# A change to a kernel

A Trainium2 kernel in raw Bass. Each change is traced through the code before it is run; then its result is given, and at the end why.

## The inputs

The reference program's inputs, by name, type and shape:

~~~text
L0_attn_x: float32 [16, 256, 128]
L0_attn_w_attn: float32 [128, 384]
L0_attn_b_attn: float32 [384]
L0_attn_w_proj: float32 [128, 128]
L0_attn_b_proj: float32 [128]
L0_ffn_router_w: float32 [128, 8]
L0_ffn_router_b: float32 [8]
L0_ffn_w1: float32 [8, 128, 1024]
L0_ffn_b1: float32 [8, 1024]
L0_ffn_w2: float32 [8, 512, 128]
L0_ffn_b2: float32 [8, 128]
L1_attn_Wq: float32 [128, 128]
L1_attn_Wk: float32 [128, 128]
L1_attn_Wv: float32 [128, 128]
L1_attn_Wo: float32 [128, 128]
L1_attn_gn_weight: float32 [128]
L1_attn_gn_bias: float32 [128]
L1_ffn_wqkv: float32 [2, 128, 1536]
L1_ffn_q_scale: float32 [2, 64]
L1_ffn_k_scale: float32 [2, 64]
L1_ffn_wo: float32 [2, 512, 128]
L1_ffn_ln_g: float32 [2, 128]
L1_ffn_ln_b: float32 [2, 128]
L1_ffn_w1: float32 [2, 128, 682]
L1_ffn_b1: float32 [2, 682]
L1_ffn_w2: float32 [2, 341, 128]
L1_ffn_b2: float32 [2, 128]
~~~

## The kernel

This version passes the check below. Parts that the changes do not touch are left out, as marked.

~~~python
import numpy as np
from contextlib import ExitStack
from dataclasses import dataclass
from typing import Callable
import concourse.bass as bass
from concourse import mybir
F32 = mybir.dt.float32
BF16 = mybir.dt.bfloat16
ACT = mybir.ActivationFunctionType
ALU = mybir.AluOpType
AX = mybir.AxisListType
P = 128
B, T = 16, 256
N = B * T
MASKED = -1e30
LH, LD, WIN = 8, 64, 64
CH = LH // 2
# ... lines 18 to 68 left out
def is_first(u):
    return isinstance(u, int) and u == 0
def at_least(u, n):
    return not isinstance(u, int) or u >= n
def local_attention(nc, g, sem, room, layer, prev, turn=0, load_table=True):
    U = B * CH
    S0, B0, H0 = turn * U, turn * B, turn * 16 * B
    wq, wo, tab = g.l1_wqkv[layer], g.l1_wo[layer], g.l1_tab[layer]
    qk_ps, ss_ps, v_ps, ol, z_ps = g.bank[0], g.bank[1], g.bank[2][:, 0:T], g.bank[2][:, T:2 * T], g.bank[7][:, 0:T]
    s_ps, pt_ps = (g.bank[3], g.bank[4]), (g.bank[5], g.bank[6])
    sq, t1, t2, tS, t3, lnn, qk, v, hT = (room[x] for x in ("sq", "t1", "t2", "tS", "t3", "lnn", "qk", "v", "hT"))
    nm, ls, rl, pr, pt, oT = (room[x] for x in ("nm", "ls", "rl", "pr", "pt", "oT"))
    h_zero, proj_ready, sq_ready = sem("h_zero"), sem("proj_ready"), sem("sq_ready")
    h_there = [sem(f"h_there{k}") for k in range(2)]
    shuffled, ts_ready, summed, ss_ready, ln_ready = sem("shuffled"), sem("ts_ready"), sem("summed"), sem("ss_ready"), sem("ln_ready")
    rn_ready, qk_ready, s_ready, nm_ready, p_ready = sem("rn_ready"), sem("qk_ready"), sem("s_ready"), sem("nm_ready"), sem("p_ready")
    rl_ready, normed, pt_ready, pt_low, pt_high = sem("rl_ready"), sem("normed"), sem("pt_ready"), sem("pt_low"), sem("pt_high")
    vp_ready, v_ready, ol_ready, o_ready, wo_ready, z_ready = sem("vp_ready"), sem("v_ready"), sem("ol_ready"), sem("o_ready"), sem("wo_ready"), sem("z_ready")
    masked = sem("masked")
    mm = nc.tensor.matmul
    def tokens(x, b):
        return x[:, ds(b * T, T)] if not isinstance(b, int) else x[:, b * T:(b + 1) * T]
# ... lines 91 to 103 left out
    def tensor(pe):
        def body(i):
            for s, b, k, j in steps(i):
# ... lines 107 to 119 left out
                if runs(u, U):
                    c, of = (j - 1) % CH, k if j else 1 - k
# ... lines 122 to 209 left out
    def scalar(act):
        if load_table:
            act.preload_act_table_set(LN_EXP)
        def body(i):
            for s, b, k, j in steps(i):
                u = s - 3
                if runs(u, U):
# ... lines 217 to 219 left out
                    for h in range(2):
                        for t in range(2):
                            ins = act.activation(pr[:, (j - 3) % 2, h, t * P:(t + 1) * P], s_ps[h][:, t * P:(t + 1) * P], ACT.Exp,
                                                 bias=nm[:, (j - 3) % 2, h, t:t + 1], accum_out=ls[:, (j - 3) % 2, h, t:t + 1])
# ... lines 224 to 305 left out
    def there(eng, s):
        eng.wait_ge(z_ready, B0 + 2 * s + 2)
    def free(eng, bank):
        last = (shuffled, qk_ready, o_ready, p_ready, p_ready, pt_low, pt_high, z_ready)
        eng.wait_ge(last[bank], B0 + B if bank == 7 else S0 + U)
    return Stage(sync=sync, tensor=tensor, scalar=scalar, vector=vector, gpsimd=gpsimd, there=there, free=free)
def pair_order(pos):
    quadrant, lane = pos // 32, pos % 32
    return 16 * quadrant + np.where(lane < 16, lane, LD // 2 + lane - 16)
def constants():
# ... lines 316 to 361 left out
    q, n = np.arange(P)[:, None], np.arange(P)[None]
    own_first = np.where((q < WIN) & (n >= WIN), P + q - n, q - n)
    b["band_q"] = np.where((np.concatenate([q - n, own_first], 1) >= 0) & (np.concatenate([q - n, own_first], 1) <= WIN), 0, MASKED)
# ... lines 365 to 381 stand in the diff
        if feed is not None:
            feed.sync(sp)
        if load is not None:
            sp.dma_start(load[0], load[1]).then_inc(load[2], 16)
    def gpsimd(pool):
        if shift:
            pool.memset(dst[64:P, :].rearrange("p (b t) -> p b t", t=T)[:, :, 0:1], 0.0).then_inc(h_zero, 1)
            for s in range(U):
# ... lines 390 to 394 left out
                if s == 0:
                    pool.wait_ge(h_zero, shifted + 1)
                pool.tensor_copy(h[64:P, :, 1:T], z[64:P, :, 0:T - 1]).then_inc(h_ready, 1)
            pool.wait_ge(h_low, SH0 + U)
            pool.wait_ge(h_ready, SH0 + U)
    def tensor(pe):
        if feed is not None:
            feed.tensor(pe, 0)
        for s in range(U + 1):
            if feed is not None and s + 1 < U:
                feed.tensor(pe, s + 1)
            if s < U:
                if feed is not None:
                    feed.there(pe, s)
                elif shift:
                    pe.wait_ge(h_low, SH0 + s + 1)
                    pe.wait_ge(h_ready, SH0 + s + 1)
# ... lines 412 to 418 stand in the diff
            u = s - 1
# ... lines 420 to 429 stand in the diff
        for s in range(U + LAG):
            u = s - LAG
            if u >= 0:
                act.wait_ge(var_ready, S0 + u + 1)
                if u >= 2:
                    act.wait_ge(r_ready, S0 + u - 1)
# ... lines 436 to 449 stand in the diff
                feed.vector(dve, u)
        for u in range(U):
# ... lines 452 to 468 stand in the diff
            prev.free(eng, bank)
    return Stage(sync=sync, tensor=tensor, scalar=scalar, vector=vector, gpsimd=gpsimd, there=there, free=free)
def gated_ffn(nc, g, sem, room, layer, last, prev, turn=0):
    W = 2 * T
    U = N // W
    NC = len(HCH)
    S0 = turn * U
    w1, b1, w2, b2 = g.l1_w1[layer], g.l1_b1[layer], g.l1_w2[layer], g.l1_b2[layer]
    gl, y = room["gl"], room["y"]
    up_ready, gl_ready, y_ready, down_ready, z_ready, x_ready = (sem(x) for x in ("up_ready", "gl_ready", "y_ready", "down_ready", "z_ready", "x_ready"))
    up_bank = ((4, 5), (6, 7), (0, 1))
    down_bank = (2, 3)
    def part(x, s):
        return x[:, ds(s * W, W)] if not isinstance(s, int) else x[:, s * W:(s + 1) * W]
# ... lines 483 to 508 left out
    def scalar(act):
        def body(i):
            for j in range(2):
                s = 2 * i + j
                if runs(s, U):
                    for c, (c0, n) in enumerate(HCH):
                        act.wait_ge(up_ready, NC * S0 + NC * s + c + 1)
                        act.activation(gl[0:n, c, :], g.bank[up_bank[c][1]][0:n], ACT.Gelu, bias=b1[0:n, NC + c:NC + c + 1]).then_inc(gl_ready, 1)
# ... lines 517 to 535 left out
    def there(eng, s):
        eng.wait_ge(*((x_ready, turn // 2 * U + s + 1) if last else (z_ready, S0 + s + 1)))
    def free(eng, bank):
        if bank in down_bank:
            eng.wait_ge(z_ready, S0 + U - 1 + down_bank.index(bank))
        else:
            eng.wait_ge(y_ready, NC * S0 + NC * U)
    return Stage(sync=nothing, tensor=tensor, scalar=scalar, vector=vector, gpsimd=nothing, there=there, free=free)
def carve(space, shapes, at=0):
    room = {}
# ... lines 546 to 548 left out
        room[name] = space[:, at:at + n].rearrange(f"p ({' '.join(axes)}) -> p {' '.join(axes)}", **dict(zip(axes, dims)))
        at += n
    return room, at
def store(nc, g, x_out, stored, prev):
    W = 2 * T
# ... lines 554 to 559 left out
def layers(nc, g, begin, late, l0_tab, r1_tab, x_out, stored):
    W = 2 * T
    with ExitStack() as ctx:
        shared, held = {}, {}
        def of(kind):
            def named(x):
                if (kind, x) not in shared:
                    shared[kind, x] = ctx.enter_context(nc.semaphore(f"{kind}_{x}"))
                return shared[kind, x]
            return named
# ... lines 570 to 578 left out
        norm = dict(norm_sq=[4, W], norm_lnv=[2, W], norm_rstd=[4, W])
# ... lines 580 to 582 left out
        space = ctx.enter_context(nc.sbuf_tensor("space", [P, sum(int(np.prod(d)) for d in att.values())], F32))
        room, end = carve(space, att)
# ... lines 585 to 588 left out
        norm_room, at = carve(space, norm)
# ... lines 590 to 599 left out
        def half(prev, n, feed):
            out = [layer_norm(nc, g, of("norm"), room, g.x, g.z, g.center, g.mean, load=late if n == 0 else None, prev=prev, feed=feed,
                              load_table=(n == 0), turn=5 * n + 1)]
            for l in range(2):
                out.append(local_attention(nc, g, of("att"), room, l, out[-1], turn=2 * n + l, load_table=(l == 1)))
                out.append(layer_norm(nc, g, of("norm"), room, g.z, g.hn, g.center, g.mean, shift=True, gain=g.l1_gain[:, l:l + 1], bias=g.l1_bias[:, l:l + 1],
                                      prev=out[-1], load_table=False, turn=5 * n + 2 + l, shifted=2 * n + l, gained=3 * n + l))
# ... lines 607 to 622 stand in the diff
        stages.append(store(nc, g, x_out, stored, stages[-1]))
        in_one_block(nc, stages)
@dataclass
# ... lines 626 to 631 left out
def project_residual(nc, g, sem, w, bias, banks, prev, turn):
    W = 2 * T
    S0 = turn * (N // W)
    out_ready, x_ready = sem("out_ready"), sem("x_ready")
    def part(x, s):
        return x[:, s * W:(s + 1) * W]
    def tensor(pe, s):
# ... lines 639 to 643 left out
        nc.tensor.matmul(g.bank[banks[s % 2]], w, part(g.hn, s), start=True, stop=True).then_inc(out_ready, 1)
    def vector(dve, s):
        dve.wait_ge(out_ready, S0 + s + 1)
        if bias is None:
            dve.tensor_tensor(part(g.x, s), g.bank[banks[s % 2]], part(g.x, s), ALU.add).then_inc(x_ready, 1)
        else:
            dve.scalar_tensor_tensor(part(g.x, s), g.bank[banks[s % 2]], bias, part(g.x, s), ALU.add, ALU.add).then_inc(x_ready, 1)
    def there(eng, s):
        eng.wait_ge(x_ready, S0 + s + 1)
    def free(eng, bank):
        if bank in banks:
            eng.wait_ge(x_ready, S0 + N // W - 1 + banks.index(bank))
        else:
            prev.free(eng, bank)
    return Feed(sync=nothing, tensor=tensor, vector=vector, there=there, free=free)
# ... lines 659 to 665 stand in the diff
    s_ps = ((g.bank[2], g.bank[3]), (g.bank[4], g.bank[5]))
    s_pair = (g.bank_pair2, g.bank_pair4)
    pt_ps = (g.bank[6], g.bank[7])
    hT, xb, turn, qk, qz, vm, nm, ls, rl, pr = (room[x] for x in ("hT", "xb", "turn", "qk", "qz", "vm", "nm", "ls", "rl", "pr"))
    pt = g.z[:, 0:SLOTS * 2 * TRI].rearrange("p (s h n) -> p s h n", s=SLOTS, h=2)
    t1, t2 = (g.z[:, 8 * TRI + n * 2 * T:8 * TRI + (n + 1) * 2 * T] for n in range(2))
    names = ("v_zero", "h_ready", "proj_ready", "xb_ready", "vp_ready", "v_ready", "swapped", "turned", "qk_ready", "qz_ready",
             "s_ready", "nm_ready", "p_ready", "rl_ready", "normed", "pt_ready", "pt_low", "pt_high", "pv_ready", "out_ready")
    (v_zero, h_ready, proj_ready, xb_ready, vp_ready, v_ready, swapped, turned, qk_ready, qz_ready,
     s_ready, nm_ready, p_ready, rl_ready, normed, pt_ready, pt_low, pt_high, pv_ready, out_ready) = (sem(x) for x in names)
    mm = nc.tensor.matmul
    def tokens(x, b):
        return x[:, ds(b * T, T)] if not isinstance(b, int) else x[:, b * T:(b + 1) * T]
# ... lines 679 to 681 left out
                yield 2 * EACH * i + EACH * k + e, 2 * i + k, k, e
    def place(k, e, lag):
        n = (EACH * k + e - lag) % (2 * EACH)
# ... lines 685 to 708 stand in the diff
                    jj, bank = e // 2, s_ps[e % 2]
                    if e % 2 == 0:
                        pe.wait_ge(qz_ready, 4 * b + jj + 1)
                    if isinstance(s, int) and s < 2:
# ... lines 713 to 716 left out
                    for n in range(2):
                        mm(bank[n].rearrange("p (a n) -> p a n", a=4)[:, 0:4:2, :], g.ident[:, :], g.tri_q.unsqueeze(1).to_broadcast([P, 2, P]),
                           start=True, stop=False, skip_group_check=True)
                    for t, cols in ((0, slice(0, P)), (1, slice(P, TRI))):
                        for n in range(2):
                            q = 2 * (e % 2) + n
                            r = slice(32 * q, 32 * q + 32)
                            ins = mm(bank[n][:, cols], qz[r, k, jj, t * P:(t + 1) * P], qk[r, k, T:T + (t + 1) * P], start=False, stop=(t == 1), skip_group_check=True)
# ... lines 725 to 733 stand in the diff
                    pe.wait_ge(normed, u + 1)
                    if is_first(u):
                        prev.free(pe, 6)
# ... lines 737 to 745 left out
                if e % 2 and runs(u, U):
# ... lines 747 to 750 left out
                    if ee == 0:
                        pe.wait_ge(v_ready, b + 1)
# ... lines 753 to 756 left out
                    for q0, col, n, kt in ((0, 0, T, 0), (P, T, P, 1)):
                        for q in range(4):
                            cs = slice(32 * q, 32 * q + 32)
# ... lines 760 to 767 stand in the diff
            if at_least(b, 1):
                pool.wait_ge(vp_ready, b)
            if is_first(b):
                prev.there(pool, 0)
            if isinstance(b, int) and b == 1:
                prev.there(pool, B // 2 - 1)
            pool.tensor_copy(hT[:, :], tokens(g.hn, b)).then_inc(h_ready, 1)
            pool.wait_ge(h_ready, b + 1)
        def total(b, k):
            pool.wait_ge(turned, b + 1)
            if at_least(b, 2):
                pool.wait_ge(s_ready, EACH * (b - 1))
            pool.tensor_tensor(qk[:, k, :], t1[:, :], t2[:, :], ALU.add).then_inc(qk_ready, 1)
            pool.wait_ge(qk_ready, b + 1)
# ... lines 782 to 795 left out
        room_free(pool)
        pool.memset(vm, 0.0).then_inc(v_zero, 1)
        pool.wait_ge(v_zero, 1)
# ... lines 799 to 823 stand in the diff
                if runs(u, U):
                    kk, ee = place(k, e, 1)
# ... lines 826 to 828 left out
                    for t, (c0, c1) in enumerate(((0, P), (P, TRI))):
                        for h in range(2):
                            ins = act.activation(pr[:, ee % SLOTS, h, c0:c1], s_ps[ee % 2][h][:, c0:c1], ACT.Exp,
                                                 bias=nm[:, ee % 2, t, h:h + 1], accum_out=ls[:, ee % 2, t, h:h + 1])
# ... lines 833 to 841 stand in the diff
                u = s - 3
                if runs(u, U):
                    kk, ee = place(k, e, 3)
                    act.wait_ge(pt_ready, u + 1)
# ... lines 846 to 865 stand in the diff
                dve.wait_ge(s_ready, EACH * (b - 1))
            dve.tensor_scalar(qz[:, k, jj, :], qk[:, k, 0:T], g.own8[:, jj:jj + 1], None, ALU.mult).then_inc(qz_ready, 1)
        def body(i):
            for s, b, k, e in steps(i):
# ... lines 870 to 883 left out
                if runs(u, U):
                    kk, ee = place(k, e, 3)
                    dve.wait_ge(pt_ready, u + 1)
                    if at_least(u, 4):
                        dve.wait_ge(pv_ready, 4 * of(b, e, 3) + ee // 2 - 1)
                    dve.tensor_copy(pt[:, ee % SLOTS, 0, :], pt_ps[0][:, 0:TRI]).then_inc(pt_low, 1)
                if e == 0 and runs(b, B) and at_least(b, 1):
# ... lines 891 to 916 stand in the diff
    s_ps = g.bank[3:7]
    ol = (g.bank[2], g.bank[7])
    hT, turn, qk, kz, vm, vn, kt, st, t1, t2 = (room[x] for x in ("hT", "turn", "qk", "kz", "vm", "vn", "kt", "st", "t1", "t2"))
    pr = g.z[:, :].rearrange("p (r j q n) -> p r j q n", r=ROUNDS, j=2, q=4)
    names = ("v_zero", "h_ready", "proj_ready", "vp_ready", "v_ready", "turned", "t2_ready", "qk_ready", "kz_ready", "ktp_ready", "kt_ready",
             "stp_ready", "st_ready", "s_ready", "p_ready", "pv_ready", "ol_ready", "out_ready")
    (v_zero, h_ready, proj_ready, vp_ready, v_ready, turned, t2_ready, qk_ready, kz_ready, ktp_ready, kt_ready,
     stp_ready, st_ready, s_ready, p_ready, pv_ready, ol_ready, out_ready) = (sem(x) for x in names)
    mm = nc.tensor.matmul
    def tokens(x, b):
        return x[:, ds(b * T, T)] if not isinstance(b, int) else x[:, b * T:(b + 1) * T]
    def steps(i):
# ... lines 929 to 955 stand in the diff
            nc.tensor.transpose(kt_ps, qk[:, k, T:T + P], g.ident32).then_inc(ktp_ready, 1)
        def state(b):
            pe.wait_ge(kt_ready, b + 1)
            mm(st_ps, kt[:, :], vn[:, :], start=True, stop=True).then_inc(stp_ready, 1)
        def body(i):
            for s, b, k, r in steps(i):
                if r == 0 and runs(b, B):
                    keys_by_token(b, k)
                if runs(b, B):
# ... lines 965 to 970 left out
                    for jl in range(2):
                        for t in range(2):
                            cs = slice(jl * T + t * P, jl * T + (t + 1) * P)
                            for q in range(4):
                                rs = slice(32 * q, 32 * q + 32)
                                ins = mm(s_ps[q][:, cs], kz[rs, k, 2 * r + jl, t * P:(t + 1) * P], qk[rs, k, t * P:(t + 1) * P],
# ... lines 977 to 983 stand in the diff
                    if rr == 0:
                        pe.wait_ge(v_ready, bb + 1)
                        if isinstance(bb, int) and bb < 2:
# ... lines 987 to 989 left out
                    for jl in range(2):
                        jj = 2 * rr + jl
                        for t in range(2):
                            for q in range(4):
                                ins = mm(ol[kk][32 * q:32 * q + 32, t * P:(t + 1) * P], vm[:, kk, t, jj * P + 32 * q:jj * P + 32 * q + 32],
                                         pr[:, rr, jl, q, t * P:(t + 1) * P], start=(jj == 0 and t == 0), stop=False, skip_group_check=True)
                        ins.then_inc(pv_ready, 1)
                    if rr == 1:
                        pe.wait_ge(st_ready, bb + 1)
                        mm(ol[kk][:, P:T], st[:, kk, :], qk[:, kk, P:T], start=False, stop=True, skip_group_check=True).then_inc(ol_ready, 1)
# ... lines 1000 to 1009 stand in the diff
            if at_least(b, 1):
                pool.wait_ge(vp_ready, b)
            if is_first(b):
                prev.there(pool, 0)
            if isinstance(b, int) and b == 2:
                prev.there(pool, B // 2 - 1)
            pool.tensor_copy(hT[:, :], tokens(g.hn, b)).then_inc(h_ready, 1)
            pool.wait_ge(h_ready, b + 1)
        def rotate(b, k):
            pool.wait_ge(turned, b + 1)
            pool.tensor_tensor(t2[:, :], turn[:, :], tab[:, 1, :], ALU.mult).then_inc(t2_ready, 1)
            pool.wait_ge(t2_ready, b + 1)
            if at_least(b, 2):
                pool.wait_ge(ol_ready, b - 1)
            pool.tensor_tensor(qk[:, k, :], t1[:, :], t2[:, :], ALU.add).then_inc(qk_ready, 1)
            pool.wait_ge(qk_ready, b + 1)
        def body(i):
            for k in range(2):
                b = 2 * i + k
                if runs(b + 1, B):
                    carry(b + 1)
                    rotate(b + 1, 1 - k)
        room_free(pool)
        pool.memset(vm, 0.0).then_inc(v_zero, 1)
        pool.wait_ge(v_zero, 1)
# ... lines 1035 to 1050 stand in the diff
                act.wait_ge(s_ready, ROUNDS * (b - 1))
            act.activation(kz[:, k, jj, :], qk[:, k, T:2 * T], ACT.Copy, scale=g.own8[:, jj:jj + 1]).then_inc(kz_ready, 1)
        def keys_by_token(b):
# ... lines 1054 to 1056 left out
            act.activation(kt[:, :], kt_ps, ACT.Copy).then_inc(kt_ready, 1)
        def body(i):
            for s, b, k, r in steps(i):
                if r == 0:
                    if runs(b, B):
                        keys_by_token(b)
                    if runs(b - 1, B):
                        act.wait_ge(ol_ready, b)
                        act.activation(tokens(g.hn, b - 1), ol[1 - k][:, 0:T], ACT.Copy).then_inc(out_ready, 1)
                    if runs(b + 1, B):
# ... lines 1067 to 1085 stand in the diff
                dve.wait_ge(ol_ready, b - 1)
            dve.scalar_tensor_tensor(st[:, k, :], st_ps, float(SD), g.head_mean, ALU.mult, ALU.mult).then_inc(st_ready, 1)
        def body(i):
            for s, b, k, r in steps(i):
                if runs(b, B):
                    dve.wait_ge(s_ready, s + 1)
                    if at_least(s, 2):
                        dve.wait_ge(pv_ready, 2 * (s - 1))
                    for jl in range(2):
                        dve.tensor_tensor(pr[:, r, jl, :, :], g.bank_quad3[:, :, jl * T:(jl + 1) * T], g.tri_01.unsqueeze(1).to_broadcast([P, 4, T]), ALU.mult).then_inc(p_ready, 1)
# ... lines 1096 to 1105 stand in the diff
        last = {0: (turned, B), 1: (st_ready, B), 2: (out_ready, B), 7: (out_ready, B)}
        eng.wait_ge(*last.get(bank, (p_ready, 4 * B)))
    return Stage(sync=nothing, tensor=tensor, scalar=scalar, vector=vector, gpsimd=gpsimd, there=there, free=free)
# ... lines 1109 to 1112 left out
def norm_and_route(nc, g, sem, sb, turn, begin=None, feed=None):
    W = 2 * T
    U = N // W
    PER = W // P
    NB = 3
    GROUPS = ((0, 1), (1, 2), (2, 4), (4, 6), (6, 8))
# ... lines 1119 to 1121 left out
    S0, G0, ONE = (turn - 1) * U, (turn - 1) * len(GROUPS), turn - 1
    FED = (3, 6, 8)
    loads, spare_rows, arrived, rest_there = begin if begin is not None else (None, None, None, nothing)
    sq, lnv, rstd = sb("sq", [P, 4, W]), sb("lnv", [P, 2, W]), sb("rstd", [P, 4, W])
# ... lines 1126 to 1140 left out
    (c_ready, sq_ready, var_ready, ln_ready, r_ready, normed_ready, xt_ps, xt_ready, logits_ready, logged,
     onehot_ready, taken_ready, rank_ready, rank_read, place_ready, stop_ps, stop_ready, id_ready, step, table_ready) = (sem(x) for x in names)
    cb, vb = g.bank[0:NB], g.bank[NB:NB + 2]
    lg_ps, rank_ps = (g.bank[k][:, 0:MOST * EX].rearrange("p (t e) -> p t e", e=EX) for k in (5, 6))
    xt_bank = g.bank[7]
    def part(x, s):
        return x[:, s * W:(s + 1) * W]
# ... lines 1148 to 1155 left out
    def tensor(pe):
        mm = nc.tensor.matmul
        for s in range(U + 5):
# ... lines 1159 to 1202 left out
            if n is not None:
                t0, t1 = (PER * u for u in GROUPS[n])
# ... lines 1205 to 1241 left out
    def vector(dve):
# ... lines 1243 to 1247 left out
        def choose(n):
            u0, u1 = GROUPS[n]
            t0, t1 = PER * u0, PER * u1
# ... lines 1251 to 1266 left out
        def place(n):
            t0, t1 = (PER * u for u in GROUPS[n])
# ... lines 1269 to 1331 left out
    def there(eng, s):
        eng.wait_ge(table_ready, ONE + 1)
    return Stage(sync=sync, tensor=tensor, scalar=scalar, vector=vector, gpsimd=gpsimd, there=there, free=None)
def experts(nc, g, sem, turn, prev):
    WC = FH // P
    UP, DOWN = 2 * FH + 2 * WC, FH + P
    DEEP = 4
    S0 = (turn - 1) * BLOCKS
    sizes_of = (("xb", DEEP * (P + 1)), ("xT", 2 * P), ("sg", 2 * FH), ("y", 2 * FH), ("out", DEEP * P))
    room, at = {}, 0
    for name, n in sizes_of:
        room[name] = g.moe_room[:, at:at + n].rearrange("p (k c) -> p k c", k=DEEP if name in ("xb", "out") else 2)
        at += n
    xb, xT, sg, y, out = (room[name] for name, n in sizes_of)
    ids = g.moe_ids
    xb_ready = [sem(f"xb_ready{k}") for k in range(DEEP)]
# ... lines 1348 to 1385 left out
    def tensor(pe):
        mm = nc.tensor.matmul
# ... lines 1388 to 1433 left out
    def vector(dve):
        if turn == 1:
            dve.wait_ge(g.early_there, 16)
        for s in range(BLOCKS + 3):
# ... lines 1438 to 1444 left out
            if 0 <= u < BLOCKS:
# ... lines 1446 to 1451 left out
                for c in range(WC):
                    cs = slice(c * P, (c + 1) * P)
# ... lines 1454 to 1458 left out
    def there(eng, s):
        for u in range(BLOCKS - DEEP, BLOCKS):
            eng.wait_ge(*scattered(u))
    return Stage(sync=sync, tensor=tensor, scalar=scalar, vector=vector, gpsimd=gpsimd, there=there, free=None)
def collect(nc, g, sem, turn, prev):
    Q = TILES // 4
    S0 = (turn - 1) * Q
    banks = (6, 7)
    yt = g.z[:, :].rearrange("p (t c) -> p t c", t=TILES)
    turned, x_ready = sem("turned"), sem("x_ready")
# ... lines 1469 to 1484 left out
    def there(eng, q):
        eng.wait_ge(x_ready, S0 + q + 1)
    def free(eng, bank):
        if bank in banks:
            eng.wait_ge(x_ready, S0 + Q - 1 + banks.index(bank))
# ... lines 1490 to 1504 left out
COMMON = tuple(k for k in WEIGHTS if k not in EARLY + LATE)
# ... lines 1506 to 1511 left out
        cf, cb, wt = sb("cf", [P, sum(f.values())]), sb("cb", [P, sum(b.values())], BF16), sb("wt", [P, sum(sizes(COMMON).values())])
# ... lines 1513 to 1517 left out
        g.center = c32["center"]
        g.mean = c32["mean"]
# ... lines 1520 to 1527 left out
        g.before, g.ones16 = c16["before"], c16["ones16"]
# ... lines 1529 to 1561 left out
        g.bank = [psum[:, k, :] for k in range(8)]
        g.bank_pair2, g.bank_pair3, g.bank_pair4 = (psum[:, k:k + 2, :] for k in range(2, 5))
        g.bank_quad3 = psum[:, 3:7, :]
        g.x, g.z, g.hn = sb("x", [P, N]), sb("z", [P, N]), sb("hn", [P, N])
# ... lines 1566 to 1647 left out
    turned = np.arange(0, inner, LD)[:, None] + own[None, 0:LD]
    turned = turned.reshape(-1)
# ... lines 1650 to 1652 left out
        wl.append(np.stack([m.reshape(P, CH, P) for m in (q[:, turned], k[:, turned], v)], 1).reshape(P, -1))
# ... lines 1654 to 1684 left out
~~~

## The check

Each version is built for the chip and then run in the instruction-level simulator with its race detector on. The run must end, and the outputs must be finite and agree with the reference within bounds. A version can fail by a data race, a semaphore race, a deadlock, NaN or inf, wrong values, a read of memory that it has not written, or a refusal by the build. The simulator fills memory that was never written with NaN and refuses most reads of bytes that still belong to an earlier tile.

## Change 1, to the kernel above

~~~diff
--- before.py
+++ after.py
@@ -365,17 +365,21 @@
     f = {k: np.ascontiguousarray(v.reshape(P, -1), np.float32) for k, v in f.items()}
     b = {k: v.reshape(P, -1) for k, v in b.items()}
     return f, b
-def layer_norm(nc, g, sem, room, src, dst, center, mean, shift=False, gain=None, bias=None, load=None, prev=None, load_table=True, turn=0, shifted=0, gained=0, feed=None):
+def layer_norm(nc, g, sem, room, src, dst, center, mean, shift=False, gain=None, bias=None, load=None, prev=None, load_table=True, turn=0, shifted=0, gained=0, feed=None, banks=((0, 1, 2, 3), (4, 5)), early=None):
     W = 2 * T
     U = N // W
-    NB, VB = 4, 2
+    NB, VB = len(banks[0]), len(banks[1])
+    early = {} if early is None else early
     LAG = 2
     FED = 4
     S0, SH0, G0 = turn * U, shifted * U, gained * U
     sq, lnv, rstd = (room[x] for x in ("norm_sq", "norm_lnv", "norm_rstd"))
     h_zero, h_low, h_ready, c_ready, sq_ready = sem("h_zero"), sem("h_low"), sem("h_ready"), sem("c_ready"), sem("sq_ready")
     var_ready, ln_ready, r_ready, normed_ready, done = sem("var_ready"), sem("ln_ready"), sem("r_ready"), sem("normed_ready"), sem("done")
-    cb, vb = g.bank[0:NB], g.bank[NB:NB + VB]
+    cb, vb = ([g.bank[k] for k in ks] for ks in banks)
+    def meanwhile(engine, eng, s):
+        for start in early.get((engine, s), ()):
+            start(eng)
     def part(x, s):
         return x[:, s * W:(s + 1) * W]
     def sync(sp):
@@ -412,7 +416,7 @@
                 elif prev is not None:
                     prev.there(pe, s)
                 if s < NB and prev is not None:
-                    prev.free(pe, s)
+                    prev.free(pe, banks[0][s])
                 if s >= NB:
                     pe.wait_ge(normed_ready, S0 + s - NB + 1)
                 nc.tensor.matmul(cb[s % NB], center, part(dst if shift else src, s), start=True, stop=True).then_inc(c_ready, 1)
@@ -420,10 +424,11 @@
             if u >= 0:
                 pe.wait_ge(sq_ready, S0 + u + 1)
                 if u < VB and prev is not None:
-                    prev.free(pe, NB + u)
+                    prev.free(pe, banks[1][u])
                 if u >= VB:
                     pe.wait_ge(ln_ready, S0 + u - VB + 1)
-                nc.tensor.matmul(vb[u % VB], mean, sq[:, u % NB, :], start=True, stop=True).then_inc(var_ready, 1)
+                nc.tensor.matmul(vb[u % VB], mean, sq[:, u % 4, :], start=True, stop=True).then_inc(var_ready, 1)
+            meanwhile("tensor", pe, s)
     def scalar(act):
         if load_table:
             act.preload_act_table_set(LN_EXP)
@@ -436,14 +441,15 @@
                 act.activation(lnv[:, u % 2, :], vb[u % VB], ACT.Ln, bias=g.tiny[:, 2:3]).then_inc(ln_ready, 1)
             if s < U:
                 act.wait_ge(c_ready, S0 + s + 1)
-                if s >= NB:
-                    act.wait_ge(var_ready, S0 + s - NB + 1)
-                act.activation(sq[:, s % NB, :], cb[s % NB], ACT.Square).then_inc(sq_ready, 1)
+                if s >= 4:
+                    act.wait_ge(var_ready, S0 + s - 3)
+                act.activation(sq[:, s % 4, :], cb[s % NB], ACT.Square).then_inc(sq_ready, 1)
             if u >= 0:
                 act.wait_ge(ln_ready, S0 + u + 1)
-                if u >= NB:
-                    act.wait_ge(normed_ready, S0 + u - NB + 1)
-                act.activation(rstd[:, u % NB, :], lnv[:, u % 2, :], ACT.Exp, scale=-0.5).then_inc(r_ready, 1)
+                if u >= 4:
+                    act.wait_ge(normed_ready, S0 + u - 3)
+                act.activation(rstd[:, u % 4, :], lnv[:, u % 2, :], ACT.Exp, scale=-0.5).then_inc(r_ready, 1)
+            meanwhile("scalar", act, s)
     def vector(dve):
         if feed is not None:
             for u in range(FED):
@@ -452,17 +458,20 @@
             if feed is not None and u + FED < U:
                 feed.vector(dve, u + FED)
             dve.wait_ge(r_ready, S0 + u + 1)
-            dve.tensor_tensor(part(dst, u), cb[u % NB], rstd[:, u % NB, :], ALU.mult).then_inc(normed_ready, 1)
+            dve.tensor_tensor(part(dst, u), cb[u % NB], rstd[:, u % 4, :], ALU.mult).then_inc(normed_ready, 1)
             if gain is not None:
                 dve.wait_ge(normed_ready, S0 + u + 1)
                 dve.tensor_scalar(part(dst, u), part(dst, u), gain, bias, ALU.mult, ALU.add).then_inc(done, 1)
+            meanwhile("vector", dve, u)
     def there(eng, s):
         eng.wait_ge(*((normed_ready, S0 + s + 1) if gain is None else (done, G0 + s + 1)))
     def free(eng, bank):
-        if bank < NB:
-            eng.wait_ge(normed_ready, S0 + U - NB + bank + 1)
-        elif bank < NB + VB:
-            eng.wait_ge(ln_ready, S0 + U - NB - VB + bank + 1)
+        if bank in banks[0]:
+            last = max(u for u in range(U) if banks[0][u % NB] == bank)
+            eng.wait_ge(normed_ready, S0 + last + 1)
+        elif bank in banks[1]:
+            last = max(u for u in range(U) if banks[1][u % VB] == bank)
+            eng.wait_ge(ln_ready, S0 + last + 1)
         elif feed is not None:
             feed.free(eng, bank)
         elif prev is not None:
@@ -607,16 +616,19 @@
                 out.append(gated_ffn(nc, g, of("gated"), room, l, l == 1, out[-1], turn=2 * n + l))
             return out
         stages, collected = sparse(1, begin, None)
-        stages.append(layer_norm(nc, g, of("norm"), norm_room, g.x, g.hn, g.center, g.mean, prev=collected, feed=collected, turn=0))
+        early = {}
+        stages.append(layer_norm(nc, g, of("norm"), norm_room, g.x, g.hn, g.center, g.mean, prev=collected, feed=collected, turn=0,
+                                 banks=((1, 2, 3), (4, 5)), early=early))
         stages.append(small_head_softmax(nc, g, of("ss"), ss_room, g.l0_w.rearrange("p (n c) -> p n c", n=3), l0_tab, g.l0_qkv_b, stages[-1],
-                                         lambda pool: collected.there(pool, 0)))
+                                         lambda pool: collected.there(pool, 0), early))
         moved, collected2 = sparse(2, None, project_residual(nc, g, of("project"), g.l0_wp, g.l0_bp, (5, 6), stages[-1], 0))
         stages += moved
         stages += half(collected2, 0, collected2)
         attended = stages[-3]
-        stages.append(layer_norm(nc, g, of("norm"), room, g.x, g.hn, g.center, g.mean, prev=stages[-1], turn=4))
+        early = {}
+        stages.append(layer_norm(nc, g, of("norm"), room, g.x, g.hn, g.center, g.mean, prev=stages[-1], turn=4, banks=((2, 3, 6), (4, 5)), early=early))
         stages.append(retention(nc, g, of("ret"), re_room, g.r1_w.rearrange("p (n c) -> p n c", n=3), r1_tab, stages[-1],
-                                lambda pool: attended.there(pool, B // 2 - 1)))
+                                lambda pool: attended.there(pool, B // 2 - 1), early))
         stages.append(layer_norm(nc, g, of("norm"), room, g.hn, g.hn, g.head_center, g.head_mean, gain=g.r1_gain, bias=g.r1_bias,
                                  prev=stages[-1], load_table=False, turn=5, gained=2))
         stages += half(stages[-1], 1, project_residual(nc, g, of("project"), g.r1_wo, None, (6, 7), stages[-1], 1))
@@ -659,7 +671,7 @@
 SH, SD = 16, 8
 EACH = 8
 TRI = 384
-def small_head_softmax(nc, g, sem, room, w, tab, bias, prev, room_free):
+def small_head_softmax(nc, g, sem, room, w, tab, bias, prev, room_free, early):
     U = B * EACH
     SLOTS = 4
     head_ps, ol = g.bank[0], g.bank[1][:, 0:T]
@@ -685,24 +697,24 @@
         return n // EACH, n % EACH
     def of(b, e, lag):
         return b if e >= lag else b - 1
+    def tensor_project(pe, b):
+        if at_least(b, 1):
+            pe.wait_ge(v_ready, b)
+        if is_first(b):
+            prev.there(pe, 0)
+            prev.free(pe, 0)
+        if isinstance(b, int) and b == 1:
+            prev.there(pe, B // 2 - 1)
+        for n in range(2):
+            ins = mm(head_ps[:, n * T:(n + 1) * T], w[:, n, :], tokens(g.hn, b), start=(n == 0), stop=(n == 1), skip_group_check=True)
+        ins.then_inc(proj_ready, 1)
+    def tensor_values(pe, b):
+        pe.wait_ge(h_ready, b + 1)
+        pe.wait_ge(xb_ready, b + 1)
+        for t in range(2):
+            ins = mm(head_ps[:, t * P:(t + 1) * P], hT[:, t * P:(t + 1) * P], w[:, 2, :], start=(t == 0), stop=(t == 1), skip_group_check=True)
+        ins.then_inc(vp_ready, 1)
     def tensor(pe):
-        def project(b):
-            if at_least(b, 1):
-                pe.wait_ge(v_ready, b)
-            if is_first(b):
-                prev.there(pe, 0)
-                prev.free(pe, 0)
-            if isinstance(b, int) and b == 1:
-                prev.there(pe, B // 2 - 1)
-            for n in range(2):
-                ins = mm(head_ps[:, n * T:(n + 1) * T], w[:, n, :], tokens(g.hn, b), start=(n == 0), stop=(n == 1), skip_group_check=True)
-            ins.then_inc(proj_ready, 1)
-        def values(b):
-            pe.wait_ge(h_ready, b + 1)
-            pe.wait_ge(xb_ready, b + 1)
-            for t in range(2):
-                ins = mm(head_ps[:, t * P:(t + 1) * P], hT[:, t * P:(t + 1) * P], w[:, 2, :], start=(t == 0), stop=(t == 1), skip_group_check=True)
-            ins.then_inc(vp_ready, 1)
         def body(i):
             for s, b, k, e in steps(i):
                 if runs(s, U):
@@ -725,9 +737,9 @@
                     ins.then_inc(s_ready, 1)
                 if runs(b + 1, B):
                     if e == 0:
-                        project(b + 1)
+                        tensor_project(pe, b + 1)
                     if e == 4:
-                        values(b + 1)
+                        tensor_values(pe, b + 1)
                 u = s - 3
                 if runs(u, U):
                     kk, ee = place(k, e, 3)
@@ -760,8 +772,6 @@
                             ins = mm(ol[cs, q0:q0 + n], vm[:, kk, kt, jj * P + 32 * q:jj * P + 32 * q + 32], pt[:, (ee + q // 2) % SLOTS, q % 2, col:col + n],
                                      start=(jj == 0 and kt == 0), stop=(jj == 3 and kt == 1), skip_group_check=True)
                     ins.then_inc(pv_ready, 1)
-        project(0)
-        values(0)
         rounds(pe, 1, B // 2 - 1, 2, body)
     def gpsimd(pool):
         def carry(b):
@@ -799,25 +809,24 @@
         carry(0)
         total(0, 0)
         rounds(pool, 1, B // 2 - 1, 2, body)
+    def scalar_biased(act, b):
+        act.wait_ge(proj_ready, b + 1)
+        if at_least(b, 1):
+            act.wait_ge(turned, b)
+        for n in range(2):
+            cs = slice(n * T, (n + 1) * T)
+            ins = act.activation(xb[:, cs], head_ps[:, cs], ACT.Identity, bias=bias[:, n:n + 1])
+        ins.then_inc(xb_ready, 1)
+    def scalar_values(act, b, k):
+        act.wait_ge(vp_ready, b + 1)
+        if at_least(b, 2):
+            act.wait_ge(pv_ready, 4 * (b - 1))
+        for kt in range(2):
+            dst = vm[:, k, kt, :].rearrange("p (j x) -> p j x", j=4)[:, :, 0:P].rearrange("p j (g y) -> p j g y", g=4)[:, :, :, 0:SD]
+            src = head_ps[:, kt * P:(kt + 1) * P].rearrange("p (g j d) -> p j g d", g=4, j=4)
+            ins = act.activation(dst, src, ACT.Copy)
+        ins.then_inc(v_ready, 1)
     def scalar(act):
-        act.wait_ge(v_zero, 1)
-        def biased(b):
-            act.wait_ge(proj_ready, b + 1)
-            if at_least(b, 1):
-                act.wait_ge(turned, b)
-            for n in range(2):
-                cs = slice(n * T, (n + 1) * T)
-                ins = act.activation(xb[:, cs], head_ps[:, cs], ACT.Identity, bias=bias[:, n:n + 1])
-            ins.then_inc(xb_ready, 1)
-        def values(b, k):
-            act.wait_ge(vp_ready, b + 1)
-            if at_least(b, 2):
-                act.wait_ge(pv_ready, 4 * (b - 1))
-            for kt in range(2):
-                dst = vm[:, k, kt, :].rearrange("p (j x) -> p j x", j=4)[:, :, 0:P].rearrange("p j (g y) -> p j g y", g=4)[:, :, :, 0:SD]
-                src = head_ps[:, kt * P:(kt + 1) * P].rearrange("p (g j d) -> p j g d", g=4, j=4)
-                ins = act.activation(dst, src, ACT.Copy)
-            ins.then_inc(v_ready, 1)
         def body(i):
             for s, b, k, e in steps(i):
                 u = s - 1
@@ -833,9 +842,9 @@
                     ins.then_inc(p_ready, 1)
                 if runs(b + 1, B):
                     if e == 0:
-                        biased(b + 1)
+                        scalar_biased(act, b + 1)
                     if e == 5:
-                        values(b + 1, 1 - k)
+                        scalar_values(act, b + 1, 1 - k)
                 if e == 4 and runs(b - 1, B):
                     act.wait_ge(pv_ready, 4 * b)
                     act.activation(tokens(g.hn, b - 1), ol, ACT.Identity, bias=bias[:, 2:3]).then_inc(out_ready, 1)
@@ -846,20 +855,18 @@
                     if at_least(u, 4):
                         act.wait_ge(pv_ready, 4 * of(b, e, 3) + ee // 2 - 1)
                     act.activation(pt[:, ee % SLOTS, 1, :], pt_ps[1][:, 0:TRI], ACT.Copy).then_inc(pt_high, 1)
-        biased(0)
-        values(0, 0)
         rounds(act, 1, B // 2 - 1, 2, body)
+    def vector_cosines(dve, b):
+        dve.wait_ge(xb_ready, b + 1)
+        if at_least(b, 1):
+            dve.wait_ge(qk_ready, b)
+        dve.tensor_tensor(t1, xb[:, :], tab[:, 0, :], ALU.mult)
+    def vector_swap(dve, b):
+        dve.stream_shuffle(turn[:, :], xb[:, :], [lane ^ 1 for lane in range(32)]).then_inc(swapped, 1)
+    def vector_sines(dve, b):
+        dve.wait_ge(swapped, b + 1)
+        dve.tensor_tensor(t2, turn[:, :], tab[:, 1, :], ALU.mult).then_inc(turned, 1)
     def vector(dve):
-        def cosines(b):
-            dve.wait_ge(xb_ready, b + 1)
-            if at_least(b, 1):
-                dve.wait_ge(qk_ready, b)
-            dve.tensor_tensor(t1, xb[:, :], tab[:, 0, :], ALU.mult)
-        def swap(b):
-            dve.stream_shuffle(turn[:, :], xb[:, :], [lane ^ 1 for lane in range(32)]).then_inc(swapped, 1)
-        def sines(b):
-            dve.wait_ge(swapped, b + 1)
-            dve.tensor_tensor(t2, turn[:, :], tab[:, 1, :], ALU.mult).then_inc(turned, 1)
         def queries(b, k, jj):
             dve.wait_ge(qk_ready, b + 1)
             if at_least(b, 2):
@@ -891,26 +898,29 @@
                     queries(b, k, 3)
                 if runs(b + 1, B):
                     if e == 1:
-                        cosines(b + 1)
+                        vector_cosines(dve, b + 1)
                     if e == 2:
-                        swap(b + 1)
+                        vector_swap(dve, b + 1)
                     if e == 3:
-                        sines(b + 1)
+                        vector_sines(dve, b + 1)
                     if e >= 5:
                         queries(b + 1, 1 - k, e - 5)
-        cosines(0)
-        swap(0)
-        sines(0)
         for jj in range(4):
             queries(0, 0, jj)
         rounds(dve, 1, B // 2 - 1, 2, body)
+    early["tensor", 4] = [lambda pe: tensor_project(pe, 0)]
+    early["tensor", 6] = [lambda pe: tensor_values(pe, 0)]
+    early["scalar", 5] = [lambda act: scalar_biased(act, 0)]
+    early["scalar", 8] = [lambda act: act.wait_ge(v_zero, 1), lambda act: scalar_values(act, 0, 0)]
+    early["vector", 4] = [lambda dve: vector_cosines(dve, 0), lambda dve: vector_swap(dve, 0)]
+    early["vector", 5] = [lambda dve: vector_sines(dve, 0)]
     def there(eng, s):
         eng.wait_ge(out_ready, 2 * s + 2)
     def free(eng, bank):
         last = ((turned, B), (out_ready, B), (p_ready, U), (p_ready, U), (p_ready, U), (p_ready, U), (pt_low, U), (pt_high, U))
         eng.wait_ge(*last[bank])
     return Stage(sync=nothing, tensor=tensor, scalar=scalar, vector=vector, gpsimd=gpsimd, there=there, free=free)
-def retention(nc, g, sem, room, w, tab, prev, room_free):
+def retention(nc, g, sem, room, w, tab, prev, room_free, early):
     ROUNDS = 2
     head_ps, side_ps = g.bank[0], g.bank[1]
     v_ps, kt_ps, st_ps = side_ps[:, 0:T], side_ps[:, T:T + P], side_ps[:, T + P:2 * T]
@@ -929,27 +939,27 @@
         for k in range(2):
             for r in range(ROUNDS):
                 yield 2 * (2 * i + k) + r, 2 * i + k, k, r
+    def tensor_project(pe, b):
+        if at_least(b, 1):
+            pe.wait_ge(turned, b)
+        if is_first(b):
+            prev.there(pe, 0)
+            prev.free(pe, 0)
+        if isinstance(b, int) and b == 2:
+            prev.there(pe, B // 2 - 1)
+        for n in range(2):
+            ins = mm(head_ps[:, n * T:(n + 1) * T], w[:, n, :], tokens(g.hn, b), start=(n == 0), stop=(n == 1), skip_group_check=True)
+        ins.then_inc(proj_ready, 1)
+    def tensor_values(pe, b):
+        pe.wait_ge(h_ready, b + 1)
+        if is_first(b):
+            prev.free(pe, 1)
+        if at_least(b, 1):
+            pe.wait_ge(st_ready, b)
+        for t in range(2):
+            ins = mm(v_ps[:, t * P:(t + 1) * P], hT[:, t * P:(t + 1) * P], w[:, 2, :], start=(t == 0), stop=(t == 1), skip_group_check=True)
+        ins.then_inc(vp_ready, 1)
     def tensor(pe):
-        def project(b):
-            if at_least(b, 1):
-                pe.wait_ge(turned, b)
-            if is_first(b):
-                prev.there(pe, 0)
-                prev.free(pe, 0)
-            if isinstance(b, int) and b == 2:
-                prev.there(pe, B // 2 - 1)
-            for n in range(2):
-                ins = mm(head_ps[:, n * T:(n + 1) * T], w[:, n, :], tokens(g.hn, b), start=(n == 0), stop=(n == 1), skip_group_check=True)
-            ins.then_inc(proj_ready, 1)
-        def values(b):
-            pe.wait_ge(h_ready, b + 1)
-            if is_first(b):
-                prev.free(pe, 1)
-            if at_least(b, 1):
-                pe.wait_ge(st_ready, b)
-            for t in range(2):
-                ins = mm(v_ps[:, t * P:(t + 1) * P], hT[:, t * P:(t + 1) * P], w[:, 2, :], start=(t == 0), stop=(t == 1), skip_group_check=True)
-            ins.then_inc(vp_ready, 1)
         def keys_by_token(b, k):
             pe.wait_ge(qk_ready, b + 1)
             pe.wait_ge(v_ready, b + 1)
@@ -977,7 +987,7 @@
                                          start=(jl == 0 and t == 0), stop=(jl == 1 and t == 1), skip_group_check=True)
                     ins.then_inc(s_ready, 1)
                 if r == 1 and runs(b + 1, B):
-                    values(b + 1)
+                    tensor_values(pe, b + 1)
                 bb, kk, rr = (b, k, 0) if r else (b - 1, 1 - k, 1)
                 if runs(bb, B):
                     pe.wait_ge(p_ready, 2 * s)
@@ -1000,10 +1010,7 @@
                 if r == 0 and runs(b, B):
                     state(b)
                 if r == 0 and runs(b + 2, B):
-                    project(b + 2)
-        project(0)
-        values(0)
-        project(1)
+                    tensor_project(pe, b + 2)
         rounds(pe, 1, B // 2 - 1, 2, body)
     def gpsimd(pool):
         def carry(b):
@@ -1035,16 +1042,16 @@
         carry(0)
         rotate(0, 0)
         rounds(pool, 1, B // 2 - 1, 1, body)
+    def scalar_values(act, b, k):
+        act.wait_ge(vp_ready, b + 1)
+        if at_least(b, 2):
+            act.wait_ge(pv_ready, 4 * (b - 1))
+        for t in range(2):
+            dst = vm[:, k, t, :].rearrange("p (j x) -> p j x", j=4)[:, :, 0:P].rearrange("p j (g y) -> p j g y", g=4)[:, :, :, 0:SD]
+            src = v_ps[:, t * P:(t + 1) * P].rearrange("p (g j d) -> p j g d", g=4, j=4)
+            act.activation(dst, src, ACT.Copy)
+        act.activation(vn[:, :], v_ps[:, 0:P], ACT.Copy).then_inc(v_ready, 1)
     def scalar(act):
-        def values(b, k):
-            act.wait_ge(vp_ready, b + 1)
-            if at_least(b, 2):
-                act.wait_ge(pv_ready, 4 * (b - 1))
-            for t in range(2):
-                dst = vm[:, k, t, :].rearrange("p (j x) -> p j x", j=4)[:, :, 0:P].rearrange("p j (g y) -> p j g y", g=4)[:, :, :, 0:SD]
-                src = v_ps[:, t * P:(t + 1) * P].rearrange("p (g j d) -> p j g d", g=4, j=4)
-                act.activation(dst, src, ACT.Copy)
-            act.activation(vn[:, :], v_ps[:, 0:P], ACT.Copy).then_inc(v_ready, 1)
         def keys(b, k, jj):
             act.wait_ge(qk_ready, b + 1)
             if at_least(b, 2):
@@ -1067,19 +1074,17 @@
                         for jj in range(4):
                             keys(b + 1, 1 - k, jj)
                 if r == 1 and runs(b + 1, B):
-                    values(b + 1, 1 - k)
-        act.wait_ge(v_zero, 1)
-        values(0, 0)
+                    scalar_values(act, b + 1, 1 - k)
         for jj in range(4):
             keys(0, 0, jj)
         rounds(act, 1, B // 2 - 1, 2, body)
+    def vector_rotate(dve, b):
+        dve.wait_ge(proj_ready, b + 1)
+        if at_least(b, 1):
+            dve.wait_ge(qk_ready, b)
+        dve.tensor_tensor(t1[:, :], head_ps, tab[:, 0, :], ALU.mult)
+        dve.stream_shuffle(turn[:, :], head_ps, [lane ^ 4 for lane in range(32)]).then_inc(turned, 1)
     def vector(dve):
-        def rotate(b):
-            dve.wait_ge(proj_ready, b + 1)
-            if at_least(b, 1):
-                dve.wait_ge(qk_ready, b)
-            dve.tensor_tensor(t1[:, :], head_ps, tab[:, 0, :], ALU.mult)
-            dve.stream_shuffle(turn[:, :], head_ps, [lane ^ 4 for lane in range(32)]).then_inc(turned, 1)
         def state(b, k):
             dve.wait_ge(stp_ready, b + 1)
             if at_least(b, 2):
@@ -1096,10 +1101,14 @@
                 if r == 0 and runs(b, B):
                     state(b, k)
                 if r == 1 and runs(b + 2, B):
-                    rotate(b + 2)
-        rotate(0)
-        rotate(1)
+                    vector_rotate(dve, b + 2)
+        vector_rotate(dve, 1)
         rounds(dve, 1, B // 2 - 1, 2, body)
+    early["tensor", 4] = [lambda pe: tensor_project(pe, 0)]
+    early["tensor", 6] = [lambda pe: tensor_values(pe, 0)]
+    early["tensor", 8] = [lambda pe: tensor_project(pe, 1)]
+    early["scalar", 8] = [lambda act: act.wait_ge(v_zero, 1), lambda act: scalar_values(act, 0, 0)]
+    early["vector", 4] = [lambda dve: vector_rotate(dve, 0)]
     def there(eng, s):
         eng.wait_ge(out_ready, 2 * s + 2)
     def free(eng, bank):
~~~

### Trace

1. The diff, in order.
 - `layer_norm`: adds `banks` and `early`. `NB, VB` come from the bank lists, `cb`/`vb` become lists, and `meanwhile` runs hooks on an engine.
 - Tensor: `prev.free` uses the listed bank numbers, and `sq[:, u % 4]` replaces `u % NB`. A hook runs after each step.
 - Scalar and vector: `sq` and `rstd` move to modulo 4 with literal 3 and 4 in the waits. Hooks are added.
 - `free`: looks up the last step of each bank.
 - `layers`: the turn 0 norm takes banks 1,2,3 and 4,5. The turn 4 norm takes 2,3,6 and 4,5. Each gets an `early` dict.
 - `small_head_softmax`: helpers are hoisted. Block 0 prologues on PE, ACT and DVE move into hooks at tensor 4/6, scalar 5/8, vector 4/5. Bank 0, `xb`, `turn`, `t1`, `t2`, `vm` are touched.
 - `retention`: the same at tensor 4/6/8, scalar 8, vector 4. `rotate(1)` stays. Banks 0 and 1, `t1`, `turn`, `vm`, `vn`.

2. Slot counts: N = 4096, W = 512, U = 8. `sq` has slot s%4. At s=4 ACT waits `var_ready >= S0+1`, so the mean matmul of u=0 has read slot 0; at s=7 it waits for S0+4, which is u=3. `rstd` at u=4 waits `normed_ready >= S0+1`, and at u=7 for S0+4. With NB=4 these equal the old numbers. PSUM: at s=3 PE waits `normed_ready >= S0+1` before reusing the first of three banks, and at s=7 for S0+5, step 4, which used the same bank (7%3 = 4%3 = 1). Square read that bank before `normed` could occur, through var, ln and r. Reuse closes.

3. Do three banks deadlock with the turn 0 feed? `normed` of u needs DVE first to finish `feed.vector(u+4)`, whose PE half is issued at step s=u+3, at the top.
 - PE s=3 issues `feed.tensor(4)`, then waits normed 1. DVE u=0 does feed 4, then needs r 1, which ACT gives at s=2 after c 3 and var 1. All are earlier.
 - PE s=4 issues feed 5, then waits normed 2. DVE u=1 needs feed 5 and r 2; ACT s=3 needs c 4 and var 2.
 - PE s=6 issues feed 7, then waits normed 4. DVE u=3 needs feed 7 and r 4; ACT s=5 needs c 6 and var 4, from PE s=5 and s=4.
 - Steps 7 and 8 have no feed left. At s=8 PE needs sq 8 and ln 6, both from ACT s=7.
 No cycle.

4. Do the softmax hooks add a cycle? Tensor 4 waits normed 1 and bank 0 free, then raises `proj_ready` to 1. ACT s=5 waits that and raises `xb_ready` to 1. DVE u=4 waits `xb_ready`, coming after r 5 from ACT s=6. PE s=6 `tensor_values` waits `xb_ready` and `h_ready`. The pool's `carry(0)` needs normed 1 and `room_free`, which is collected part 0, both met. DVE u=5 waits its own `swapped`. ACT s=8 waits `v_zero` and `vp_ready` 1 from PE s=6. Each wait points backward in the chain.

5. The shared buffer: `t1` and `t2` lie in `g.z` columns 3072 to 4095. `collect` has `yt = g.z[:, :]` over the same bytes, and it is the feed still running. Can DVE overwrite tiles that PE has yet to transpose? These are tiles 24 to 31, parts 6 and 7. The hook runs after u=4, and `if feed is not None and u + FED < U` made DVE perform `feed.vector(7)` at u=3. That vector half consumes the transposed part 7, so PE's reads of `z` are over. PE completes matmuls in program order, as the Trainium skill's TensorE page states, so part 6 is over too. The wait inside `collect` is in left-out lines, but its vector half must follow its PE half for the passing version to be correct. An earlier hook would have raced; u=4 does not.

6. Bank 0 in turn 0: the norm uses 1 to 5 and the feed `banks = (6, 7)`, so bank 0 has no concurrent user. `prev.free(pe, 0)` falls through to `feed.free`, the same object that the old norm asked for bank 0. Projection writes, ACT reads and raises `xb_ready`, `tensor_values` overwrites after that wait, ACT reads again and raises `v_ready`, and `tensor_project(pe, 1)` waits `v_ready` 1. The reads of `tokens(g.hn, 0)` are columns 0 to 255, written by normed 1. The Trainium skill's PSUM page makes any two engines in one bank and quadrant a collision, and these waits keep them apart.

7. `free` afterwards: for banks (1,2,3) the last u are 6, 7, 5, so the waits are S0+7, S0+8, S0+6. For (4,5) they are 6 and 7. Turn 4 (2,3,6) gives the same. Banks 0, 1 and 7 of turn 4 fall to `prev.free` of `gated_ffn`, which waits `y_ready` at NC*S0+NC*U, the last use of its up banks. Does retention ask about bank 6, newly held by the norm? Its frees for banks 3 to 6 are in left-out lines; the old chain had to ask there as well, since 6 is an up bank of the feed-forward stage. No printed line shows it missing.

8. Retention hooks. PE s=4 project(0) after normed S0+1 and bank 0 free. DVE u=4 rotates and raises `turned` to 1. PE s=6 values waits `h_ready` and bank 1 free. PE s=8 project(1) waits `turned` 1 and reads columns 256 to 511, still part 0. ACT s=8 waits `v_zero`, then `vp_ready` 1. DVE `vector_rotate(dve, 1)` after the norm waits `proj_ready` 2 and `qk_ready` 1 from the pool, whose rotate waits `turned` 1. Values, and counts on every semaphore, match the old prologue order.

9. Room contents: are `t1` and `turn` of `re_room` still held by others at DVE u=4? The feed-forward stage's final residual on DVE precedes this norm on the same queue, after its down matmuls read `y`. Overlap with `norm_sq` depends on left-out carving; the pool already wrote `vm` and `hT` of this room during the norm, guarded only by attention and normed 1, so the room is laid out clear of it as far as the lines show. In `ss_room` the pool did the same, and `at` is returned after `norm_room`.

10. Hook plumbing: the dict is passed before `small_head_softmax` fills it, and `early = {}` later binds a new object, leaving the first intact. Hooks fire when `in_one_block` runs, so all keys exist. Scalar reaches s=9, tensor s=8, vector u=7; every key is in range. Operators and operands are unchanged, and Copy and Identity already ran under the same table.

11. Forecast: no fault follows from the printed lines. The riskiest new access is `t1` written into `g.z` during the feed, closed by `feed.vector(dve, u + FED)` having handled part 7 at u=3. The residual risk is the unseen room carving and bank frees. A pass is expected.

Verdict before the run: it passes the check (chance of passing: 87 in 100).

### Result

The version passed the check. It also gave the right result on a Trainium2 chip.

## Why change 1 passed

A near version deadlocked:

~~~text
DeadlockException: Deadlock detected!
simulate(): machine quiescent with 15 timeline(s) still parked — deadlock:
  Core 0: DVE waits for PL, PL waits for DVE.
  The program has branches, so an instruction said to be still to come may never run.
  Core 0: DVE is stuck at I-14994 (TensorScalarPtr, kernel.py:874): ss_qk_ready (Sem181) is 0 and must be >= 1. PL I-20477 (TensorTensor, kernel.py:79
~~~

From that version to this one:

~~~diff
--- before.py
+++ after.py
@@ -370,5 +370,5 @@
     U = N // W
     NB, VB = len(banks[0]), len(banks[1])
-    early = early or {}
+    early = {} if early is None else early
     LAG = 2
     FED = 4
~~~

The easiest break is one line in `layer_norm`: `early = {} if early is None else early`. `layers` passes an empty dict to `layer_norm`, and the attention stage fills it only afterwards. An empty dict is not None, so `meanwhile` keeps the caller's object and, when the engine functions run, finds `early["tensor", 4]` and the other hooks.

The near version has `early = early or {}`. By Python's rule an empty dict is falsy, so `layer_norm` binds a private dict that nobody fills. The block 0 prologue, apart from the `queries(0, 0, jj)` calls, had left `tensor`, `scalar` and `vector` of the softmax, so that part is then never issued. The message fits: DVE is stuck at I-14994, a TensorScalarPtr, with `ss_qk_ready` 0 where 1 is needed. That is the `tensor_scalar` of `queries(0, 0, jj)`, which waits `qk_ready` at `b + 1`. The Pool TensorTensor I-20477 is likely the add in `total(0, 0)`, behind `pool.wait_ge(turned, b + 1)`; its wait is cut off. Only `vector_sines(dve, 0)` would raise `turned` to 1, and it sits in the lost hooks.

The deciding rule comes from the code, with the message confirming it. The chip run of the passing version gave the right result.

The trace in hindsight. The forecast was right. Step 10 came nearest: it saw that the dict is passed before it is filled, but it never quoted the `early is None` test that keeps the object shared. Step 11 named `t1` in `g.z` as riskiest instead.

Step 5 is false in "An earlier hook would have raced": `meanwhile` runs at the end of a step, and `feed.vector(7)` is issued within u=3, so a hook at u=3 would already follow it.

The counts in steps 2, 3, 7 and 8 recount correctly. Step 5 on `collect`, step 7 on retention's frees and step 9 on room carving rested on left-out lines; the result settles those doubts for the shapes run.

To carry over. When work moves into hooks held in a dict that is passed empty and filled later, check that the receiver keeps that very object: `or {}` replaces an empty dict, an `is None` test does not.
